# A change to a kernel

A Trainium2 kernel in raw Bass for eight cores. Each change is traced through the code before it is run; then its result is given, and at the end why.

## The inputs

From the reference program:

~~~python
kernel_name = 'mk_seq_postln_d1_jaxref_1024_76fb9e'
def setup_inputs(seed: int = 0):
    np.random.seed(seed)
    _w = jnp.asarray
    def _L0_attn_setup():
        import jax, jax.numpy as jnp
        import numpy as np
        N_HEADS = 16
        ROPE_BASE = 10000.0
        def _rope_tables(seq_len, d_head, dtype):
            inv_freq = 1.0 / ROPE_BASE ** (jnp.arange(0, d_head, 2, dtype=jnp.float32) / d_head)
            t = jnp.arange(seq_len, dtype=jnp.float32)
            freqs = t[:, None] * inv_freq[None, :]
            return (jnp.cos(freqs).astype(dtype), jnp.sin(freqs).astype(dtype))
        def _apply_rope(x, cos, sin):
            half = x.shape[-1] // 2
            x1, x2 = (x[..., :half], x[..., half:])
            return jnp.concatenate([x1 * cos - x2 * sin, x2 * cos + x1 * sin], axis=-1)
        key = jax.random.key(seed)
        k1, k2, k3 = jax.random.split(key, 3)
        d_model = 1024
        x = jax.random.normal(k1, (2, 2048, d_model), dtype=jnp.float32)
        w_qkv = jax.random.normal(k2, (d_model, 3 * d_model), dtype=jnp.float32) * d_model ** (-0.5)
        w_out = jax.random.normal(k3, (d_model, d_model), dtype=jnp.float32) * d_model ** (-0.5)
        return {'x': x, 'w_qkv': w_qkv, 'w_out': w_out}
    _L0_attn_in = _L0_attn_setup()
    def _L0_ffn_setup():
        import jax, jax.numpy as jnp
        import numpy as np
        HIDDEN = 1024
        INNER = 4096
        def _weight_quant(w):
            scale = 1.0 / jnp.clip(jnp.mean(jnp.abs(w)), 1e-05)
            wq = jnp.clip(jnp.round(w * scale), -1.0, 1.0) / scale
            return w + jax.lax.stop_gradient(wq - w)
        def _act_quant(x):
            scale = 127.0 / jnp.clip(jnp.max(jnp.abs(x), axis=-1, keepdims=True), 1e-05)
            xq = jnp.clip(jnp.round(x * scale), -128.0, 127.0) / scale
            return x + jax.lax.stop_gradient(xq - x)
        def _bitlinear(x, w):
            return jnp.einsum('bsi,oi->bso', _act_quant(x), _weight_quant(w))
        key = jax.random.key(seed)
        k0, k1, k2, k3 = jax.random.split(key, 4)
        x = jax.random.normal(k0, (4, 2048, HIDDEN), dtype=jnp.float32)
        w_gate = jax.random.normal(k1, (INNER, HIDDEN), dtype=jnp.float32) / np.sqrt(HIDDEN)
        w_up = jax.random.normal(k2, (INNER, HIDDEN), dtype=jnp.float32) / np.sqrt(HIDDEN)
        w_down = jax.random.normal(k3, (HIDDEN, INNER), dtype=jnp.float32) / np.sqrt(INNER)
        return {'x': x, 'w_gate': w_gate, 'w_up': w_up, 'w_down': w_down}
    _L0_ffn_in = _L0_ffn_setup()
    _d = {
        "L0_attn_x": _L0_attn_in["x"],
        "L0_attn_w_qkv": _L0_attn_in["w_qkv"],
        "L0_attn_w_out": _L0_attn_in["w_out"],
        "L0_ffn_w_gate": _L0_ffn_in["w_gate"],
        "L0_ffn_w_up": _L0_ffn_in["w_up"],
        "L0_ffn_w_down": _L0_ffn_in["w_down"],
    }
    _x0 = _d["L0_attn_x"]
    _d["L0_attn_x"] = jax.random.normal(jax.random.fold_in(jax.random.key(seed), 1), (8, 2048, 1024), dtype=_x0.dtype)
    del _x0
    return _d
~~~

## The kernel

This version passes the check below. Parts that the changes do not touch are left out, as marked.

~~~python
import contextlib
import numpy as np
import ml_dtypes
import concourse.bass as bass
import concourse.mybir as mybir
from concourse.bass_utils import run_bass_kernel_spmd
F32 = mybir.dt.float32
F16 = mybir.dt.float16
BF16 = mybir.dt.bfloat16
FP8 = mybir.dt.float8e4
AF = mybir.ActivationFunctionType
ALU = mybir.AluOpType
AXX = mybir.AxisListType.X
S = 2048
D = 1024
H = 16
DH = 64
NP = 8
INNER = 4096
NT = 16
NW = INNER * D
CSTAB = 25.0
UN = 2048
# ... lines 24 to 28 left out
RND16 = 1536.0
F8_STEP = 2.0 ** -9
# ... lines 31 to 34 left out
class Lane:
# ... lines 36 to 41 left out
    def need(self, after):
        want = []
        for tok in after:
            if tok is None:
                continue
            sem, val = tok
            if self.seen.get(sem.name, 0) >= val:
                continue
            self.seen[sem.name] = val
            want = [w for w in want if w[0].name != sem.name] + [tok]
        return want
    def do(self, fn, *after):
        self.n += 1
        self.q.append((fn, self.need(after), self.sem, 1))
        return (self.sem, self.n)
    def quiet(self, fn, *after):
        self.q.append((fn, self.need(after), None, 0))
    def dma(self, slot, out, in_, *after):
        slot.n += 16
        self.q.append((lambda e: e.dma_start(out=out, in_=in_),
                       self.need(after), slot.sem, 16))
        return (slot.sem, slot.n)
    def turn(self, slot, out, in_, *after):
        slot.n += 16
        self.q.append((lambda e: e.dma_start_transpose(out=out, in_=in_),
                       self.need(after), slot.sem, 16))
        return (slot.sem, slot.n)
    def emit(self, eng):
        for fn, want, sem, k in self.q:
            last = None
            if self.embed and want:
                last = want[-1]
                want = want[:-1]
            for s, v in want:
                eng.wait_ge(s, v)
            ins = fn(eng)
            if last is not None:
                ins.wait_op(last[0], last[1], "sem-ge")
            if sem is not None:
                ins.then_inc(sem, k)
class Slot:
# ... lines 83 to 85 left out
    def tok(self):
        return (self.sem, self.n)
def build_program():
    nc = bass.Bass("TRN2", target_bir_lowering=False)
    d_x = nc.dram_tensor("x", [S, D], F32, kind="ExternalInput").ap()
    d_xu = nc.dram_tensor("xu", [8, 128, UN], F32, kind="ExternalInput").ap()
    d_wqk = nc.dram_tensor("wqk", [8, 128, UN], F32, kind="ExternalInput").ap()
    d_wv = nc.dram_tensor("wv", [4, 128, UN], F32, kind="ExternalInput").ap()
    d_wo = nc.dram_tensor("wo", [4, 128, UN], F32, kind="ExternalInput").ap()
    d_wg = nc.dram_tensor("wg", [16, 128, UN], F32, kind="ExternalInput").ap()
    d_wu = nc.dram_tensor("wu", [16, 128, UN], F32, kind="ExternalInput").ap()
    d_wd = nc.dram_tensor("wd", [16, 128, UN], F32, kind="ExternalInput").ap()
    d_cst = nc.dram_tensor("cst", [128, NCST], F32, kind="ExternalInput").ap()
    d_pos = nc.dram_tensor("pos", [128, 512], F32, kind="ExternalInput").ap()
# ... lines 100 to 108 stand in the diff
        def sem(name):
            return es.enter_context(nc.semaphore(name))
        pe = Lane(sem("pe"), False)
        act = Lane(sem("act"), True)
        dve = Lane(sem("dve"), True)
        pool = Lane(sem("pool"), True)
        sp = Lane(sem("sp"), False)
        def slots(name, n):
            return [Slot(sem(f"{name}{i}")) for i in range(n)]
        place = {"n": 0}
        def at(name, off, shape, dt):
            place["n"] += 1
            size = int(np.prod(shape[1:])) * mybir.dt.size(dt)
            assert SB0 + off + size <= SBEND, (off, shape)
            t = nc.alloc_sbuf_tensor_at(f"{name}_{place['n']}", [shape[0], int(np.prod(shape[1:]))],
                                        dt, offset=SB0 + off)
            v = t[:]
            if len(shape) == 3:
                v = v.rearrange("p (a b) -> p a b", a=shape[1])
            if len(shape) == 4:
                v = v.rearrange("p (a b c) -> p a b c", a=shape[1], b=shape[2])
            return v
        K = 1024
        cst = at("cst", 0, [128, NCST], F32)
        ones = at("ones", 320, [128, 128], F32)
# ... lines 134 to 139 stand in the diff
        o_xT = O
        o_V = o_xT + 32 * K
        o_QK = o_V + 32 * K
        o_cs = o_QK + 24 * K
        o_E = o_cs + 8 * K
        o_LR = o_E + 10 * K
        o_ao = o_LR + 8 * K
        o_wqk = o_ao + 2 * K
        o_swp = o_wqk + 8 * K
        o_pb = o_swp + 8 * K
        o_ring = o_pb + 16 * K
        xT = at("xT", o_xT, [128, 8, S], BF16)
        V = at("V", o_V, [128, NT, H * DH], BF16)
        QK = [[at("QK", o_QK + (2 * b + w) * 4 * K, [128, S], BF16) for w in range(2)] for b in range(3)]
        cosT = at("cosT", o_cs, [128, S], BF16)
        sinT = at("sinT", o_cs + 4 * K, [128, S], BF16)
        E = [at("E", o_E + i * 2 * K, [128, 2, 512], BF16) for i in range(5)]
        Lb = [at("Lb", o_LR + i * 2 * K, [128, 512], F32) for i in range(2)]
        Rb = [at("Rb", o_LR + (2 + i) * 2 * K, [128, 512], F32) for i in range(2)]
        ao = [at("ao", o_ao + i * K, [128, 512], BF16) for i in range(2)]
        wqk = [at("wqk", o_wqk + i * 4 * K, [128, 8, 256], BF16) for i in range(2)]
        swp = [at("swp", o_swp + i * 4 * K, [128, S], BF16) for i in range(2)]
        wv = at("wv", o_pb, [128, 8, 1024], BF16)
        cmp_ = [at("cmp", o_pb + i * 4 * K, [128, UN], FP8) for i in range(2)]
        f8o = [at("f8o", o_pb + 8 * K + i * 2 * K, [128, UN], FP8) for i in range(4)]
        NR = 7
        ring = [at("ring", o_ring + i * 8 * K, [128, UN], F32) for i in range(NR)]
        tb = [at("tb", o_E + i * 2 * K, [128, 512], F32) for i in range(8)]
        tbb = [at("tbb", o_E + (16 + i) * K, [128, 512], BF16) for i in range(3)]
        TG = at("TG", o_xT, [128, 8, 4096], FP8)
        TD = at("TD", o_V, [128, 32, 1024], FP8)
        TU = at("TU", o_ring, [128, 8, 4096], FP8)
        wo = at("wo", o_wqk, [128, 8, 1024], BF16)
        h = at("h", o_QK, [128, 8, 512], F32)
        y2 = [at("y2", o_QK + 16 * K, [128, 1024], F32)]
        xqT = [at("xqT", o_cs + i * 2 * K, [128, 8, 128], BF16) for i in range(2)]
# ... lines 176 to 188 stand in the diff
        AV = [banks(f"av_{i}") for i in range(2)]
        SU = banks("su")
        PJ = banks("pj")
        G = [SC[0][:, i * 512:(i + 1) * 512] for i in range(2)]
        U = [SC[1][:, i * 512:(i + 1) * 512] for i in range(2)]
        DN = AV
        OP = PJ
        def c_(i):
            return cst[:, i:i + 1]
        for i, v in enumerate(CONST_VALS):
            nc.const_aps.register(F32, v, c_(3 + i))
        s_c = slots("sc", 4)
        t_cst = sp.dma(s_c[0], cst, d_cst)
        t_pos = sp.dma(s_c[1], tb[0], d_pos)
        t_one = sp.dma(s_c[3], ones, d_ones)
        s_ring = slots("rg", NR)
        free = [None] * NR
        pend = []
        def load(src, i):
            t = sp.dma(s_ring[i], ring[i], src, free[i])
            pend.append((i, t))
        def take():
            return pend.pop(0)
        src = [d_wqk[0], d_xu[0], d_xu[1]] + [d_wv[i] for i in range(4)]
        src += [d_xu[i] for i in range(2, 8)]
        kinds = ["qk", "x", "x"] + ["v"] * 4 + ["x"] * 6
        wsrc = [d_wg, d_wu, d_wd]
        NK = 4
        bg = []
        for m in range(3):
# ... lines 219 to 226 stand in the diff
        rest = bg[npre:]
        per = -(-len(rest) // 7)
        for c in range(7):
            if c + 2 < 8:
                k = next(k for k in range(len(rest)) if rest[k][0] != "B" or rest[k][2] < 16 - NK)
                seq += rest[:k] + [("qk", c + 2)]
                seq += rest[k:per]
# ... lines 234 to 249 stand in the diff
                load(allsrc[nload["n"]], i)
                nload["n"] += 1
        for i in range(NR):
            top_up(i)
        f_hi, f_lo = c_(0), c_(1)
        a1 = dve.do(lambda e: e.tensor_scalar(tb[1], tb[0], f_hi, 0.0, ALU.mult, ALU.add), t_cst, t_pos)
        a2 = dve.do(lambda e: e.scalar_tensor_tensor(tb[2], tb[0], f_lo, tb[1], ALU.mult, ALU.add), a1)
        a3 = dve.do(lambda e: e.tensor_scalar(tb[3], tb[2], INV2PI, RND32, ALU.mult, ALU.add), a2)
        a4 = dve.do(lambda e: e.tensor_scalar(tb[4], tb[3], -RND32, 0.0, ALU.add, ALU.add), a3)
        a5 = dve.do(lambda e: e.scalar_tensor_tensor(tb[5], tb[4], -TPI_HI, tb[2], ALU.mult, ALU.add), a4)
        a6 = dve.do(lambda e: e.scalar_tensor_tensor(tb[6], tb[4], -TPI_LO, tb[5], ALU.mult, ALU.add), a5)
        a7 = dve.do(lambda e: e.tensor_scalar(tb[7], tb[6], PI_CL, -PI_CL, ALU.min, ALU.max), a6)
        b1 = act.do(lambda e: e.activation(tbb[0], tb[7], AF.Sin), a7)
        b2 = act.do(lambda e: e.activation(tbb[1], tb[7], AF.Sin, scale=-1.0), a7)
        b3 = act.do(lambda e: e.activation(tb[1], tb[7], AF.Sin, scale=0.5), a7)
        a8 = dve.do(lambda e: e.tensor_tensor(tb[3], tb[1], tb[1], ALU.mult), b3)
        a9 = dve.do(lambda e: e.tensor_scalar(tbb[2], tb[3], -2.0, 1.0, ALU.mult, ALU.add), a8)
        s_t = slots("tb", 2)
        for k, tk in ((1, b2), (0, b1), (2, a9)):
            for q in range(4):
                pool.dma(s_t[0], d_tab[k][:, q * 512:(q + 1) * 512],
                         tbb[k][q * 32:(q + 1) * 32, :], tk)
        tt = s_t[0].tok()
        for b in range(4):
            pool.dma(s_t[1], cosT[b * 32:(b + 1) * 32, :], d_tab[2], tt)
            pool.dma(s_t[1], sinT[b * 32:(b + 1) * 32, :], d_tab[0 if b % 2 else 1], tt)
        t_tab = s_t[1].tok()
# ... lines 277 to 291 left out
        wqk_free = [None, None]
# ... lines 293 to 297 left out
        for kd in kinds:
            i, tk = take()
            if kd == "qk":
                t_wqk[0] = cast(wqk[0], i, tk)
            elif kd == "x":
                nb, hf = nx // 2, nx % 2
                nx += 1
                t_x[(nb, hf)] = cast(xT[:, hf * 4:hf * 4 + 4, nb * 512:(nb + 1) * 512], i, tk)
            else:
                n, hf = nv // 2, nv % 2
# ... lines 308 to 311 left out
        swp_free = [None] * 2
        qk_free = [None] * 3
        t_rope = {}
        fill = []
        def proj_group(c, w, nb, bk="pj"):
            B = PJ if bk == "pj" else SU
            out = []
            for kc in range(8):
                def one(kc=kc):
                    toks = []
                    if kc == 0:
                        while c not in t_wqk:
                            bg_item()
                        toks = [t_wqk[c], t_x[(nb, 0)], t_x[(nb, 1)], pj_free[bk]]
                    cuts = ((0, 128),) if c == 0 else ((0, 64), (64, 128))
                    for a, z in cuts:
                        fn = lambda e, a=a, z=z: e.matmul(
# ... lines 329 to 336 left out
                    dst = QK[c % 3][w][:, nb * 512:(nb + 1) * 512]
# ... lines 338 to 345 left out
        def rope(c, w, t2):
            X, W = QK[c % 3][w], swp[w]
# ... lines 348 to 361 left out
        def later(n, fn):
            todo.append((clock["n"] + n, fn))
# ... lines 364 to 380 left out
        def run_thr():
            while thr_due:
                m = thr_due.pop(0)
                if t_thr[m] is None:
                    thresholds(m)
        hold = {}
        t_wo = []
        t_thr = [None] * 3
        f8n = {"n": 0}
        s_f8 = slots("f8", 4)
        f8tok = [None] * 4
        cmp_free = [None, None]
        t_tern = [[], [], []]
        t_wvdone = {}
        def bg_item():
            u = seq.pop(0)
            i, tk = hold.pop((u[1], u[2])) if kept(u) else take()
            if u[0] == "qk":
                c = u[1]
                t_wqk[c] = dve.do(lambda e: e.tensor_copy(wqk[c % 2],
                                  ring[i].rearrange("p (a b) -> p a b", a=8)), tk, wqk_free[c % 2])
# ... lines 402 to 420 stand in the diff
                    later(2, lambda: top_up(i))
                if n == 15:
                    later(3, lambda: thr_due.append(m))
                return
            while t_thr[m] is None:
                if len(fill) % 8 == 0:
                    if m not in thr_due:
                        thr_due.append(m)
                    run_thr()
                else:
                    fill.pop(0)()
# ... lines 432 to 434 left out
            rs = wsc[:, m * 4:m * 4 + 1]
            t1 = dve.do(lambda e: e.tensor_scalar(cmp_[k], ring[i], rs, F8_STEP, ALU.mult, ALU.min, saturate=False),
                        tk, t_thr[m], cmp_free[k], t_wvdone["t"])
            t2 = dve.do(lambda e: e.tensor_scalar(f8o[k4], cmp_[k], -F8_STEP, 1.0 / F8_STEP,
                                                  ALU.max, ALU.mult, saturate=False),
                        t1, f8tok[k4])
            cmp_free[k] = t2
            free[i] = t2
            slot = s_f8[k4]
            f8tok[k4] = (slot.sem, slot.n + 16)
            t_tern[m].append(f8tok[k4])
            def store():
# ... lines 447 to 464 left out
        for nb in range(4):
# ... lines 466 to 469 left out
            for hf in range(2):
                for tq in range(4 * nb, 4 * nb + 4):
                    b = vn % 4
                    vn += 1
                    for kc in range(8):
                        fn = lambda e, kc=kc, b=b, tq=tq, hf=hf: e.matmul(
# ... lines 476 to 484 left out
                    dst = V[:, tq, hf * 512:(hf + 1) * 512]
                    sv = VB[b]
                    vb_free[b] = act.do(lambda e, dst=dst, sv=sv: e.activation(dst, sv, AF.Copy), t)
                    t_V[(tq, hf)] = vb_free[b]
# ... lines 489 to 495 left out
        SC = [t.rearrange("p (a b) -> p a b", a=2) for t in SC]
        LAG = 3
        NE = 5
        steps = [(c, j, kc) for c in range(NP) for j in range(4) for kc in range(4 * j + 4)]
        nstep = len(steps)
        t_exp = {}
        t_av = {}
        t_E = {}
        av_free = [None, None]
        su_free = pj_free["su"]
        r_free = [None, None]
        s_ao = slots("ao", 2)
        s_aop = slots("aop", 2)
        ao_last = [None, None]
        ao_tok = {}
        nfill = 0.0
# ... lines 512 to 518 stand in the diff
            c, j, kc = steps[s]
            r = kc - 4 * j
            lo = 128 * r if r > 0 else 0
            Q, Kt = QK[c % 3]
            out = SC[s % 2]
            toks = [t_rope[(c, 0)], t_rope[(c, 1)], t_exp.get(s - 2)]
            if s < 2:
                toks += [vb_free[2 * s], vb_free[2 * s + 1]]
            for hh in range(2):
                p0 = hh * 64
                fn = lambda e, p0=p0, hh=hh: e.matmul(
                    out[:, hh, lo:512], Kt[p0:p0 + 64, kc * 128:(kc + 1) * 128],
                    Q[p0:p0 + 64, j * 512 + lo:(j + 1) * 512], start=True, stop=True)
                if hh == 0:
                    pe.quiet(fn, *toks)
                else:
                    t = pe.do(fn)
            Et = E[s % NE]
            more = [t_av.get(s - NE)]
            if s < NE:
                more += [t_tabw]
            t2 = act.do(lambda e: e.activation(Et[:, :, lo:512], out[:, :, lo:512], AF.Exp,
                                               bias=c_(4), scale=0.125), t, *more)
            t_exp[s] = t2
# ... lines 543 to 548 left out
        def attend(s):
            c, j, kc = steps[s]
# ... lines 551 to 554 left out
            for what in range(2):
                for hh in range(2):
                    dst = (AV[n % 2], SU)[what][hh * 64:(hh + 1) * 64, lo:512]
                    w = (V[:, kc, (2 * c + hh) * 64:(2 * c + hh + 1) * 64], onesb)[what]
                    fn = lambda e, hh=hh, w=w, dst=dst: e.matmul(dst, w, E[s % NE][:, hh, lo:512],
                                                                 start=st_, stop=sp_)
                    toks = []
                    if what == 0 and hh == 0:
                        toks = [t_E[s], t_V[(kc, c // 4)], t_onb]
                        if kc == 0:
                            toks += [av_free[n % 2]]
                    if what == 1 and hh == 0 and kc == 0:
                        toks = [su_free]
                    if what == 1 and hh == 1:
                        t_av[s] = pe.do(fn)
                    else:
                        pe.quiet(fn, *toks)
            if sp_:
                finish_block(c, j, n, t_av[s])
        def finish_block(c, j, n, t):
# ... lines 575 to 577 left out
            e1 = act.do(lambda e: e.activation(Lb[p], SU, AF.Ln), t, *more)
            su_free = e1
            e2 = act.do(lambda e: e.activation(Rb[p], Lb[p], AF.Exp, scale=-1.0), e1, r_free[p])
            def norm():
                o = ao[p]
                n2 = dve.do(lambda e: e.tensor_tensor(o, AV[p], Rb[p], ALU.mult), e2, ao_last[p], *more)
                r_free[p] = n2
                av_free[p] = n2
# ... lines 586 to 600 stand in the diff
        aot_free = [None, None]
        xt_free = [None, None]
        t_in = {}
        def load_tile(t):
            p = t % 2
            q, sl = (sp, s_in) if t > 1 else (pool, s_inp)
            a = q.dma(sl[p], aot[p], d_aor.rearrange("c p s -> p c s")[:, :, t * 128:(t + 1) * 128],
                      aot_free[p], *[ao_tok[(c, t // 4)] for c in range(NP)])
            b = q.dma(sl[2 + p], xt[p], d_x[t * 128:(t + 1) * 128, :], xt_free[p])
            t_in[t] = (a, b)
        op_free = None
        s_xr = Slot(sem("xr"))
        s_hr = slots("hr", 4)
        xraw_free = [None]
        hraw_free = [None] * 4
        t_xraw = {}
        t_hraw = {}
        g_free = [None, None]
        u_free = [None, None]
        dn_free = [None, None]
        sg_free = [None, None]
        h_free = [None] * 8
# ... lines 623 to 629 stand in the diff
            return st[:, k:k + 1]
        def cols(t, i, n):
            k = (t % 5) * 36 + i
            return st[:, k:k + n]
        tk1 = {}
        t_y1 = {}
        t_xq = {}
        t_xqT = {}
# ... lines 638 to 651 stand in the diff
                    pe.quiet(fn, t_in[t][0], *t_wo, op_free)
                elif c < 7:
# ... lines 654 to 662 stand in the diff
                aot_free[p] = tm
                xt_free[p] = a
# ... lines 665 to 676 stand in the diff
            g = dve.do(lambda e: e.reciprocal(col(t, 18), col(t, 17)), f)
            dve.do(lambda e: e.tensor_tensor(col(t, 19), col(t, 17), gmean, ALU.mult))
# ... lines 679 to 684 stand in the diff
            xq_free = t_xraw[t] = sp.turn(s_xr, xraw, xq[0], t_xq[t], xraw_free[0])
        def xtrans(t):
            o = xqT[t % 2].rearrange("p a b -> p (a b)")
            t_xqT[t] = dve.do(lambda e: e.tensor_scalar(o, xraw.rearrange("p a b -> p (a b)"), -RND16, None, ALU.add),
                              t_xraw[t], xqT_free[t % 2])
            xraw_free[0] = t_xqT[t]
        def gateup(t, n):
            b = n % 2
            x_ = xqT[t % 2]
            for dst, W, wt in ((G[b], TG, t_w[0][n // 2]), (U[b], TU, t_w[1][n // 2])):
                fr = g_free[b] if dst is G[b] else u_free[b]
                for kc in range(8):
                    fn = lambda e, kc=kc, dst=dst, W=W: e.matmul(
# ... lines 698 to 704 stand in the diff
                        tm = pe.do(fn)
                if W is TG:
                    a = act.do(lambda e: e.activation(sg[b], G[b], AF.Silu, scale=col(t, 19)),
                               tm, t_hs[t], sg_free[b])
                    g_free[b] = a
                else:
                    if n == 7:
                        xqT_free[t % 2] = tm
                    c = dve.do(lambda e: e.tensor_tensor(h[:, n, :], U[b], sg[b], ALU.mult),
                               tm, a, h_free[n])
                    u_free[b] = c
                    sg_free[b] = c
                    t_h2[n] = dve.do(lambda e: e.tensor_reduce(col(t, 21 + n), h[:, n, :], AXX, ALU.max,
                                                               apply_absolute_value=True), c)
        def hquant(t):
            a = dve.do(lambda e: e.tensor_reduce(col(t, 29), cols(t, 21, 8), AXX, ALU.max), t_h2[7])
            b = dve.do(lambda e: e.tensor_scalar(col(t, 30), col(t, 29), col(t, 20), 1e-5,
                                                 ALU.mult, ALU.max), a, t_hs[t])
# ... lines 723 to 729 stand in the diff
                                                             bias=c_(6), scale=col(t, 32)),
# ... lines 731 to 799 stand in the diff
                c, j, kc = steps[s]
                if j == 0 and kc == 0:
                    while not all((c, w) in t_rope for w in range(2)):
                        if fill and len(fill) > 64 * (NP - 1 - c):
                            fill.pop(0)()
                        tick()
                    if c > 0:
# ... lines 807 to 809 left out
                while fill and nfill >= 1:
                    if s == skip:
                        break
                    nfill -= 1
                    fill.pop(0)()
                    if len(fill) % 8 == 0:
                        skip = s + 1
                        break
                if len(fill) % 8 == 0:
                    run_thr()
# ... lines 820 to 826 stand in the diff
                bgdone -= 1
# ... lines 828 to 860 stand in the diff
            sp.emit(e)
            for sl in s_out:
                if sl.n:
                    e.wait_ge(sl.sem, sl.n)
        @block.tensor
        def _(e):
# ... lines 867 to 877 left out
def _units(w, cols):
    kk, nn = w.shape
    per = UN // cols
    a = w.reshape(kk // 128 // per, per, 128, nn // cols, cols)
    a = a.transpose(3, 0, 2, 1, 4).reshape(-1, 128, UN)
    return np.ascontiguousarray(a)
def kernel(L0_attn_x, L0_attn_w_qkv, L0_attn_w_out, L0_ffn_w_gate, L0_ffn_w_up,
# ... lines 885 to 901 left out
    fr = np.tile(if64, 4)
# ... lines 903 to 921 left out
~~~

## The check

Each version is built for the chip and then run in the instruction-level simulator with its race detector on. The run must end, and the outputs must be finite and agree with the reference within bounds. A version can fail by a data race, a semaphore race, a deadlock, NaN or inf, wrong values, a read of memory that it has not written, or a refusal by the build. The simulator fills memory that was never written with NaN and refuses most reads of bytes that still belong to an earlier tile.

## Change 1, to the kernel above

~~~diff
--- before.py
+++ after.py
@@ -100,9 +100,10 @@
     d_ones = nc.dram_tensor("ones", [128, 128], F32, kind="ExternalInput").ap()
     d_out = nc.dram_tensor("out", [S, D], F32, kind="ExternalOutput").ap()
     d_tern = [nc.dram_tensor(f"tern{m}", [128, 16 * UN], FP8, kind="Internal").ap()
-              for m in range(3)]
+              for m in range(2)]
     d_aor = nc.dram_tensor("aor", [NP, 128, S], BF16, kind="Internal").ap()
-    d_rcp = nc.dram_tensor("rcp", [NP * 4, 1024], F32, kind="Internal").ap()
+    d_hq = nc.dram_tensor("hqs", [NT, 128, INNER], F16, kind="Internal").ap()
+    d_y1 = nc.dram_tensor("y1s", [NT, 128, D], F32, kind="Internal").ap()
     d_tab = nc.dram_tensor("tab", [3, 32, S], BF16, kind="Internal").ap()
     es = contextlib.ExitStack()
     with es:
@@ -134,6 +135,8 @@
         part = at("part", 832, [128, 3, 16], F32)
         wsc = at("wsc", 1024, [128, 16], F32)
         tiny = at("tiny", 1088, [128, 64], F32)
+        dsc = at("dsc", 64, [128, NT], F32)
+        st2 = at("st2", 128, [128, 40], F32)
         st = at("st", 1344, [128, 180], F32)
         onesb = at("onesb", 2080, [128, 64], BF16)
         O = 2208
@@ -176,13 +179,16 @@
         sg = [at("sg", o_cs + 4 * K + i * K, [128, 512], BF16) for i in range(2)]
         hq = at("hq", o_E, [128, 8, 512], F16)
         hqT = at("hqT", o_LR, [128, 32, 128], BF16)
-        y1 = [at("y1", o_pb + i * 4 * K, [128, 1024], F32) for i in range(4)]
+        y1 = [at("y1", o_pb + i * 4 * K, [128, 1024], F32) for i in range(2)]
+        yr = [at("yr", o_pb + (2 + i) * 4 * K, [128, 1024], F32) for i in range(2)]
         o_tail = o_ring + 32 * K
         xt = [at("xt", o_tail + i * 8 * K, [128, 1024], F32) for i in range(2)]
         aot = [at("aot", o_tail + 4 * K + i * 8 * K, [128, 8, 128], BF16) for i in range(2)]
         xq = [at("xq", o_tail + 6 * K, [128, 1024], F16)]
         xraw = at("xraw", o_tail + 14 * K, [128, 8, 128], F16)
         hraw = at("hraw", o_tail + 16 * K, [128, 32, 128], F16)
+        dstg = [at("dstg", o_tail + 16 * K, [128, UN], F32), at("dstg", o_LR, [128, UN], F32)]
+        dcmp = [at("dcmp", o_QK + 16 * K + i * 2 * K, [128, UN], FP8) for i in range(2)]
         def banks(name, n=1):
             return es.enter_context(nc.psum_tensor(name, [128, n * 512], F32))[:]
         SC = [banks(f"sc_{i}", 2) for i in range(2)]
@@ -219,8 +225,8 @@
             bg += [("A", m, i) for i in range(NK if m else 0, 16)]
             if m < 2:
                 bg += [("A", m + 1, i) for i in range(NK)]
-            bg += [("B", m, i) for i in range(16 - NK, 16)]
-            bg += [("B", m, i) for i in range(16 - NK)]
+                bg += [("B", m, i) for i in range(16 - NK, 16)]
+                bg += [("B", m, i) for i in range(16 - NK)]
         seq = [("qk", 1)]
         npre = 15
         seq += bg[:npre]
@@ -234,16 +240,14 @@
                 rest = rest[per:]
             else:
                 seq += rest
-        seq += [("wo", i) for i in range(4)]
         def kept(u):
             return u[0] == "B" and u[2] >= 16 - NK
         def src_of(u):
             if u[0] == "qk":
                 return d_wqk[u[1]]
-            if u[0] == "wo":
-                return d_wo[u[1]]
             return wsrc[u[1]][u[2]]
         allsrc = list(src) + [src_of(u) for u in seq if not kept(u)]
+        allsrc += [d_wo[i] for i in range(4)]
         nload = {"n": 0}
         def top_up(i):
             if nload["n"] < len(allsrc):
@@ -402,19 +406,12 @@
                 free[i] = t_wqk[c]
                 later(2, lambda: top_up(i))
                 return
-            if u[0] == "wo":
-                q = u[1]
-                t_wo.append(dve.do(lambda e: e.tensor_copy(wo[:, 2 * q:2 * q + 2, :],
-                                   ring[i].rearrange("p (a b) -> p a b", a=2)),
-                                   tk, *wqk_free, *swp_free))
-                free[i] = t_wo[-1]
-                return
             kind, m, n = u
             if kind == "A":
                 t = dve.do(lambda e: e.tensor_reduce(part[:, m, n:n + 1], ring[i], AXX, ALU.add,
                                                      apply_absolute_value=True), tk)
                 t_part[m] = t
-                if n >= 16 - NK:
+                if n >= 16 - NK and m < 2:
                     hold[(m, n)] = (i, t)
                 else:
                     free[i] = t
@@ -512,7 +509,7 @@
         for c in range(1, NP):
             fill += pair_proj(c)
         bgdone = 0.0
-        bgrate = (len(seq) - 4) / float(nstep - 41)
+        bgrate = len(seq) / float(nstep - 58)
         blk = {"n": 0}
         t_lastsc = None
         def scores(s):
@@ -586,15 +583,15 @@
                 def store():
                     q, sl = (sp, s_ao) if c < NP - 1 else (pool, s_aop)
                     ao_tok[(c, j)] = ao_last[p] = q.dma(sl[p], d_aor[c][:, j * 512:(j + 1) * 512], o, n2)
-                later(2 if c < NP - 1 else 4, store)
-            later(4, norm)
-        s_w = slots("w2", 12)
-        t_w = [[], [], []]
+                later(2, store)
+            later(4 if c < NP - 1 else 2, norm)
+        s_w = slots("w2", 8)
+        t_w = [[None] * 4, [None] * 4]
         def load_w(m, dst, cells, q, *after):
             n = cells // 4
-            t_w[m].append(sp.dma(s_w[4 * m + q], dst[:, n * q:n * (q + 1), :],
+            t_w[m][q] = sp.dma(s_w[4 * m + q], dst[:, n * q:n * (q + 1), :],
                                  d_tern[m][:, q * 8192:(q + 1) * 8192].rearrange(
-                                     "p (a b) -> p a b", a=n), *after, *t_tern[m]))
+                                     "p (a b) -> p a b", a=n), *after, *t_tern[m])
         s_in = slots("in", 4)
         s_inp = slots("inp", 4)
         s_out = slots("ot", 2)
@@ -623,7 +620,15 @@
         hq_free = [None] * 8
         xq_free = None
         xqT_free = [None, None]
-        y1_free = [[], [], [], []]
+        y1_free = [[], []]
+        yr_free = [None, None]
+        s_y1 = slots("y1", 2)
+        s_yr = slots("yr", 2)
+        s_hs = slots("hs", 4)
+        t_y1s = {}
+        t_yr = {}
+        t_hs_ = {}
+        LAGD = 4
         gmean, umean, dmean = wsc[:, 2:3], wsc[:, 6:7], wsc[:, 10:11]
         def col(t, i):
             k = (t % 5) * 36 + i
@@ -638,14 +643,18 @@
         t_hq = {}
         t_hqT = {}
         t_h2 = {}
+        bank_free = {}
+        def cols2(t, i, n):
+            k = (t % 2) * 20 + i
+            return st2[:, k:k + n]
         t_stat = {}
         t_dn = {}
         t_hs = {}
-        def outproj(t, hf):
+        def outproj(t, hf, cs=range(8)):
             nonlocal op_free
             p = t % 2
-            y = y1[t % 4]
-            for c in range(8):
+            y = y1[p]
+            for c in cs:
                 fn = lambda e, c=c: e.matmul(OP, aot[p][:, c, :], wo[:, c, hf * 512:(hf + 1) * 512],
                                              start=(c == 0), stop=(c == 7))
                 if c == 0:
@@ -654,9 +663,11 @@
                     pe.quiet(fn)
                 else:
                     tm = pe.do(fn)
+            if cs[-1] < 7:
+                return
             a = dve.do(lambda e: e.tensor_tensor(y[:, hf * 512:(hf + 1) * 512], OP,
                                                  xt[p][:, hf * 512:(hf + 1) * 512], ALU.add),
-                       tm, t_in[t][1], *y1_free[t % 4])
+                       tm, t_in[t][1], *y1_free[p])
             op_free = a
             b = dve.do(lambda e: e.bn_stats(cols(t, 6 * hf, 6), y[:, hf * 512:(hf + 1) * 512]), a)
             if hf == 1:
@@ -665,12 +676,16 @@
                 if t + 2 < NT:
                     load_tile(t + 2)
                 tk1[t] = dve.do(lambda e: e.bn_aggr(cols(t, 12, 2), cols(t, 0, 12)), b)
-        def norm1(t):
-            y = y1[t % 4]
-            a = act.do(lambda e: e.activation(col(t, 14), col(t, 13), AF.Sqrt, bias=c_(5)), tk1[t])
-            b = dve.do(lambda e: e.reciprocal(col(t, 15), col(t, 14)), a)
+        def norm1(t, early=False):
+            y = y1[t % 2]
+            if early:
+                a = act.do(lambda e: e.activation(col(t, 14), col(t, 13), AF.Ln, bias=c_(5)), tk1[t])
+                b = act.do(lambda e: e.activation(col(t, 15), col(t, 14), AF.Exp, scale=-0.5), a)
+            else:
+                a = act.do(lambda e: e.activation(col(t, 14), col(t, 13), AF.Sqrt, bias=c_(5)), tk1[t])
+                b = dve.do(lambda e: e.reciprocal(col(t, 15), col(t, 14)), a)
             c = dve.do(lambda e: e.tensor_scalar(y, y, col(t, 12), col(t, 15), ALU.subtract, ALU.mult), b)
-            t_y1[t] = c
+            t_y1s[t] = sp.dma(s_y1[t % 2], d_y1[t], y, c)
             d = dve.do(lambda e: e.tensor_reduce(col(t, 16), y, AXX, ALU.max, apply_absolute_value=True), c)
             f = dve.do(lambda e: e.tensor_scalar(col(t, 17), col(t, 16), 1e-5, 1.0 / 127.0,
                                                  ALU.max, ALU.mult), d)
@@ -679,6 +694,7 @@
             t_hs[t] = dve.do(lambda e: e.tensor_tensor(col(t, 20), col(t, 17), umean, ALU.mult))
             t_xq[t] = act.do(lambda e: e.activation(xq[0], y, AF.Identity, bias=c_(6), scale=col(t, 18)),
                              g, xq_free)
+            y1_free[t % 2] = [t_y1s[t], t_xq[t]]
             xturn(t)
         def xturn(t):
             nonlocal xq_free
@@ -698,7 +714,7 @@
                         dst, x_[:, kc, :], W[:, n, kc * 512:(kc + 1) * 512],
                         start=(kc == 0), stop=(kc == 7))
                     if kc == 0:
-                        pe.quiet(fn, t_xqT[t], wt, fr, *(end1 if t == 0 else ()))
+                        pe.quiet(fn, t_xqT[t], wt, fr)
                     elif kc < 7:
                         pe.quiet(fn)
                     else:
@@ -723,7 +739,7 @@
             c = dve.do(lambda e: e.reciprocal(col(t, 31), col(t, 30)), b)
             d = dve.do(lambda e: e.tensor_scalar(col(t, 32), col(t, 31), col(t, 20), 127.0,
                                                  ALU.mult, ALU.mult), c)
-            dve.do(lambda e: e.tensor_scalar(col(t, 33), col(t, 30), dmean, 1.0 / 127.0,
+            dve.do(lambda e: e.tensor_scalar(dsc[:, t:t + 1], col(t, 30), dmean, 1.0 / 127.0,
                                              ALU.mult, ALU.mult))
             for n in range(8):
                 t_hq[n] = act.do(lambda e, n=n: e.activation(hq[:, n, :], h[:, n, :], AF.Identity,
@@ -731,69 +747,140 @@
                                  d, hq_free[n])
                 h_free[n] = t_hq[n]
                 if n % 2 == 1:
-                    hturn(n // 2)
-        def hturn(g):
-            t_hraw[g] = sp.turn(s_hr[g], hraw[:, g * 8:(g + 1) * 8, :],
-                                hq[:, 2 * g:2 * g + 2, :].rearrange("p a b -> p (a b)"),
-                                t_hq[2 * g + 1], hraw_free[g])
-            hq_free[2 * g] = hq_free[2 * g + 1] = t_hraw[g]
-        def htrans(g):
+                    g = n // 2
+                    t_hs_[(t, g)] = sp.dma(s_hs[g], d_hq[t][:, g * 1024:(g + 1) * 1024],
+                                           hq[:, 2 * g:2 * g + 2, :].rearrange("p a b -> p (a b)"), t_hq[n])
+                    hq_free[n - 1] = hq_free[n] = t_hs_[(t, g)]
+        def hturn(t, g):
+            t_hraw[g] = sp.turn(s_hr[g], hraw[:, g * 8:(g + 1) * 8, :], d_hq[t][:, g * 1024:(g + 1) * 1024],
+                                t_hs_[(t, g)], hraw_free[g])
+        def yload(t):
+            t_yr[t] = sp.dma(s_yr[t % 2], yr[t % 2], d_y1[t], t_y1s[t], yr_free[t % 2])
+        def htrans(t, g):
             o = hqT[:, g * 8:(g + 1) * 8, :].rearrange("p a b -> p (a b)")
             r = hraw[:, g * 8:(g + 1) * 8, :].rearrange("p a b -> p (a b)")
-            t_hqT[g] = dve.do(lambda e: e.tensor_scalar(o, r, -RND16, None, ALU.add), t_hraw[g], t_dn.get("last"))
+            t_hqT[g] = dve.do(lambda e: e.tensor_scalar(o, r, -RND16, None, ALU.add), t_hraw[g], t_dn.get(g))
             hraw_free[g] = t_hqT[g]
-        def down(t):
-            for kc in range(32):
-                for hf in range(2):
-                    fn = lambda e, kc=kc, hf=hf: e.matmul(
-                        DN[hf], hqT[:, kc, :], TD[:, kc, hf * 512:(hf + 1) * 512],
-                        start=(kc == 0), stop=(kc == 31))
-                    if kc == 31 and hf == 1:
-                        tm = pe.do(fn)
-                    else:
-                        pe.quiet(fn, *([t_hqT[kc // 8], t_w[2][kc // 8], dn_free[hf]] if kc % 8 == 0 else ()))
-            t_dn["last"] = tm
-            y = y1[t % 4]
+            if t + 1 < NT:
+                hturn(t + 1, g)
+        def down(t, banks_, last=False):
+            order = [(kc, hf) for kc in range(32) for hf in range(2)]
+            if last:
+                order = [(kc, hf) for hf in range(2) for kc in range(32)]
+            tm = [None, None]
+            for kc, hf in order:
+                fn = lambda e, kc=kc, hf=hf: e.matmul(
+                    banks_[hf], hqT[:, kc, :], TD[:, kc, hf * 512:(hf + 1) * 512],
+                    start=(kc == 0), stop=(kc == 31))
+                toks = []
+                if kc % 8 == 0:
+                    toks = [t_hqT[kc // 8], bank_free.get(id(banks_[hf]))]
+                if kc % 2 == 0:
+                    toks.append(t_td[kc // 2])
+                if kc % 8 == 7 and (hf == 1 or kc == 31):
+                    want = pe.need(toks)
+                    assert not want
+                    t_ = pe.do(fn)
+                    if hf == 1:
+                        t_dn[kc // 8] = t_
+                    if kc == 31:
+                        tm[hf] = t_
+                else:
+                    pe.quiet(fn, *toks)
+            return tm
+        def evac(t, banks_, tm):
+            y = yr[t % 2]
             o = y2[0]
             for hf in range(2):
                 sl = slice(hf * 512, (hf + 1) * 512)
                 a = dve.do(lambda e, sl=sl, hf=hf: e.scalar_tensor_tensor(
-                    o[:, sl], DN[hf], col(t, 33), y[:, sl], ALU.mult, ALU.add),
-                    tm, t_y1[t], s_out[0].tok())
-                dn_free[hf] = a
-                b = dve.do(lambda e, sl=sl, hf=hf: e.bn_stats(cols(t, 6 * hf, 6), o[:, sl]), a)
-            y1_free[t % 4] = [a]
-            t_stat[t] = dve.do(lambda e: e.bn_aggr(cols(t, 12, 2), cols(t, 0, 12)), b)
+                    o[:, sl], banks_[hf], dsc[:, t:t + 1], y[:, sl], ALU.mult, ALU.add),
+                    tm[hf], t_yr[t], s_out[0].tok())
+                bank_free[id(banks_[hf])] = a
+                b = dve.do(lambda e, sl=sl, hf=hf: e.bn_stats(cols2(t, 6 * hf, 6), o[:, sl]), a)
+            yr_free[t % 2] = a
+            t_stat[t] = dve.do(lambda e: e.bn_aggr(cols2(t, 12, 2), cols2(t, 0, 12)), b)
         def norm2(t):
             o = y2[0]
-            a = act.do(lambda e: e.activation(col(t, 14), col(t, 13), AF.Sqrt, bias=c_(5)), t_stat[t])
-            b = dve.do(lambda e: e.reciprocal(col(t, 15), col(t, 14)), a)
-            c = dve.do(lambda e: e.tensor_scalar(o, o, col(t, 12), col(t, 15), ALU.subtract, ALU.mult), b)
-            sp.dma(s_out[0], d_out[t * 128:(t + 1) * 128, :], o, c)
-        stage = {"n": 0}
+            a = act.do(lambda e: e.activation(cols2(t, 14, 1), cols2(t, 13, 1), AF.Sqrt, bias=c_(5)), t_stat[t])
+            b = dve.do(lambda e: e.reciprocal(cols2(t, 15, 1), cols2(t, 14, 1)), a)
+            for hf in range(2):
+                sl = slice(hf * 512, (hf + 1) * 512)
+                c = dve.do(lambda e, sl=sl: e.tensor_scalar(o[:, sl], o[:, sl], cols2(t, 12, 1), cols2(t, 15, 1),
+                                                            ALU.subtract, ALU.mult), b)
+                sp.dma(s_out[0], d_out[t * 128:(t + 1) * 128, sl], o[:, sl], c)
+        s_ds = slots("ds", 2)
+        t_ds = {}
+        ds_free = [None, None]
+        dcmp_free = [None, None]
+        t_td = {}
+        t_op = {}
+        def dload(i):
+            t_ds[i] = sp.dma(s_ds[i % 2], dstg[i % 2], d_wd[i], ds_free[i % 2])
+        def dunit(i, step):
+            k = i % 2
+            if step == 0:
+                rs = wsc[:, 8:9]
+                t_op[i] = dve.do(lambda e: e.tensor_scalar(dcmp[k], dstg[k], rs, F8_STEP, ALU.mult, ALU.min,
+                                                           saturate=False), t_ds[i], t_thr[2], dcmp_free[k])
+                ds_free[k] = t_op[i]
+                if i + 2 < 16:
+                    dload(i + 2)
+            else:
+                o = TD[:, 2 * i:2 * i + 2, :].rearrange("p a b -> p (a b)")
+                t_td[i] = dcmp_free[k] = dve.do(lambda e: e.tensor_scalar(o, dcmp[k], -F8_STEP, 1.0 / F8_STEP,
+                                                                          ALU.max, ALU.mult, saturate=False),
+                                                t_op[i], end1[0])
+        stage = {"tg": 0, "tu": 0, "wo": 0, "in": 0}
+        wo_in = []
+        def tu(q):
+            load_w(1, TU, 8, q, free[q])
+        def put_wo(q):
+            i, tk = wo_in[q]
+            t_wo.append(dve.do(lambda e: e.tensor_copy(wo[:, 2 * q:2 * q + 2, :],
+                                                       ring[i].rearrange("p (a b) -> p a b", a=2)),
+                               tk, *wqk_free, *swp_free))
+            free[i] = t_wo[-1]
+            if i < 4:
+                tu(i)
         def last_pair(s):
             nonlocal op_free, xq_free
-            if stage["n"] == 0 and not fill:
-                stage["n"] = 1
+            if not stage["tg"] and not fill:
+                stage["tg"] = 1
                 for q in range(4):
-                    later(1 + 6 * q, lambda q=q: load_w(0, TG, 8, q, wqk_free[(NP - 1) % 2]))
-            if stage["n"] == 1 and not seq:
-                stage["n"] = 2
+                    later(1 + 4 * q, lambda q=q: load_w(0, TG, 8, q, wqk_free[(NP - 1) % 2]))
+            if not stage["tu"] and not seq and t_thr[2] is not None:
+                stage["tu"] = 1
+                wo_in.extend(take() for q in range(4))
+                held = [i for i, tk in wo_in]
+                for n, q in enumerate(q for q in range(4) if q not in held):
+                    later(2 + 3 * n, lambda q=q: tu(q))
+            if stage["tu"] and not stage["wo"] and all((NP - 1, w) in t_rope for w in range(2)):
+                stage["wo"] = 1
                 for q in range(4):
-                    load_w(1, TU, 8, q, *free[0:4])
+                    later(1 + q, lambda q=q: put_wo(q))
+            if stage["wo"] and not stage["in"] and len(t_wo) == 4 and (NP - 1, 0) in ao_tok:
+                stage["in"] = 1
                 xt_free[:] = [free[4], free[5]]
                 aot_free[:] = [free[4], free[5]]
                 xq_free = free[4]
                 xraw_free[0] = free[5]
-                hraw_free[:] = [free[6]] * 4
-                y1_free[:] = [[cmp_free[0]], [cmp_free[1]], [f8tok[0], f8tok[1]], [f8tok[2], f8tok[3]]]
+                ds_free[0] = free[6]
+                y1_free[:] = [[cmp_free[0]], [cmp_free[1]]]
+                yr_free[:] = [None, None]
                 op_free = pj_free["pj"]
-            if stage["n"] == 2 and (NP - 1, 0) in ao_tok:
-                stage["n"] = 3
                 load_tile(0)
                 load_tile(1)
-                for i in range(4):
-                    later(9 + 2 * i, lambda i=i: outproj(i // 2, i % 2))
+                n = 8
+                for t in range(2):
+                    for hf in range(2):
+                        for a in range(2):
+                            later(n, lambda t=t, hf=hf, a=a: outproj(t, hf, range(4 * a, 4 * a + 4)))
+                            n += 1
+                    if t == 0:
+                        later(n, lambda: norm1(0, True))
+                later(n + 6, lambda: xtrans(0))
+                later(n + 6, lambda: norm1(1, True))
         skip = -1
         for s in range(nstep + LAG):
             if s < nstep:
@@ -820,7 +907,7 @@
             if s >= LAG:
                 attend(s - LAG)
             tick()
-            if s < nstep and c >= NP - 2:
+            if c >= NP - 2:
                 last_pair(s)
             bgdone += bgrate
             while seq and bgdone >= 1:
@@ -828,33 +915,60 @@
                 bg_item()
         end1 = [(pe.sem, pe.n), (act.sem, act.n)]
         flush()
-        dn_free[:] = av_free
-        norm1(0)
-        xtrans(0)
-        norm1(1)
-        for q in range(4):
-            load_w(2, TD, 32, q, *end1)
-        for t in range(NT + 1):
-            if t + 2 < NT:
-                outproj(t + 2, 0)
-            for n in range(8):
-                if t < NT:
+        assert 0 in t_xqT and 1 in t_xq
+        ds_free[1] = r_free[1]
+        g_free[:] = [t_exp[nstep - 2]] * 2
+        u_free[:] = [t_exp[nstep - 1]] * 2
+        bank_free[id(DN[0])], bank_free[id(DN[1])] = av_free
+        dload(0)
+        dload(1)
+        for t in range(NT + LAGD):
+            td = t - LAGD
+            if t < NT:
+                if t + 2 < NT:
+                    outproj(t + 2, 0)
+                if t == LAGD - 1:
+                    pass
+                if td >= 0:
+                    yload(td)
+                for n in range(8):
                     gateup(t, n)
-                if n == 1 and t + 2 < NT:
-                    outproj(t + 2, 1)
-                if t >= 1 and n % 2 == 0:
-                    htrans(n // 2)
-                if n == 3 and t >= 2:
-                    norm2(t - 2)
-                if n == 7 and t + 1 < NT:
-                    xtrans(t + 1)
-                if n == 7 and t + 2 < NT:
-                    norm1(t + 2)
-            if t < NT:
+                    if t < LAGD:
+                        dunit(4 * t + n // 2, n % 2)
+                    if n == 1 and t + 2 < NT:
+                        outproj(t + 2, 1)
+                    if td >= 0 and n % 2 == 0:
+                        htrans(td, n // 2)
+                    if n == 3 and td >= 1:
+                        norm2(td - 1)
+                    if n == 7 and t + 1 < NT:
+                        xtrans(t + 1)
+                    if n == 7 and t + 2 < NT:
+                        norm1(t + 2)
+                if t == LAGD - 1:
+                    for g in range(4):
+                        hraw_free[g] = t_op[14]
+                        hturn(0, g)
                 hquant(t)
-            if t >= 1:
-                down(t - 1)
-        norm2(NT - 1)
+                if td >= 0:
+                    tm = down(td, DN)
+                    if t + 1 < NT:
+                        evac(td, DN, tm)
+                    else:
+                        held = (td, DN, tm)
+            else:
+                B = DN if (t - NT) % 2 else G
+                if t == NT:
+                    bank_free[id(G[0])], bank_free[id(G[1])] = g_free
+                yload(td)
+                for g in range(4):
+                    htrans(td, g)
+                tm = down(td, B, td == NT - 1)
+                evac(*held)
+                norm2(held[0])
+                held = (td, B, tm)
+        evac(*held)
+        norm2(held[0])
         block = es.enter_context(nc.Block())
         @block.sync
         def _(e):
~~~

### Trace

1. Inventory, in diff order.
- `d_tern` shrinks to 2; `d_rcp` goes; DRAM `d_hq` and `d_y1` appear.
- New small tiles: `dsc` at 64 and `st2` at 128.
- `y1` has 2 copies and `yr` takes the other 8 KiB. `dstg` and `dcmp` overlay old areas.
- `bg` loses the B units of m=2. `wo` leaves `seq` and goes to the end of `allsrc`. `hold` applies only for m<2. `bgrate` changes.
- Delays of `norm` and `store` change; `t_w` is indexed by q.
- `outproj` is split by `cs`; `norm1` gets an Ln/Exp form and stores y1; `gateup` drops `end1`.
- `hquant` stores hq to DRAM; `hturn`, `htrans`, `down`, `evac`, `norm2` are rewritten with LAGD=4.
- `dunit` quantises w_down straight into `TD`; `last_pair` and the main loop are new.

2. Small tiles. `dsc` is 16*4 bytes, 64..128; `st2` is 160 bytes, 128..288; `ones` starts at 320. `cst` occupies NCST*4 bytes from 0, and the NCST line is left out. Printed literal indices reach column 6 (28 bytes). `cols2` tops out at 20+16=36, inside `st2`.

3. Sequence. `bg` = 36+32+12 = 80; 15 go first, the rest is 65, and per = 10. Trips c=0..5 take 60 and c=6 takes 5, so `next` never meets an empty list. `seq` is 1+15+65+6 = 87. qk(c) sits near 16+11(c-2). If 16 items were already used, the rate is 71/262 = 0.27, placing qk(7) near step 207. Pair 5's projections are forced by step 200, so `wqk_free[1]` is current. For qk(4): about step 85 against 80. Narrow, but ordered.

4. Does `take()` four times return the wo loads? The last A unit schedules `later(2, top_up)`, while thresholds follow `later(3, ...)`, and the stage demands `t_thr[2] is not None`. All earlier entries are consumed, so `pend` holds exactly the four wo units.

5. `TU` quarter q is 8 KiB, equal to ring[q]. Quarters not in `held` load behind `free[q]`. A held slot below 4 loads only after `put_wo` sets `free[i] = t_wo[-1]`. The m=1 ternary stores precede A(2,4..15), so their tokens come from issued DMAs. `wo` waits for `*wqk_free, *swp_free`.

6. Tail overlays. ring[4] holds xt[0], aot[0], xq; ring[5] holds xt[1], aot[1], xraw; ring[6] is `dstg[0]`. Their guards `free[4]`, `free[5]`, `free[6]` are read only when `len(t_wo) == 4`, so a wo unit held there is covered.

7. `dstg[1]` covers all of Lb/Rb. `r_free[1]` is block 31's norm on VectorE. It waits for e2, which read Lb[1], and follows block 30's norm. The parity line of `p` is left out; `AV[p]` next to `AV[n % 2]` agrees. Good.

8. `yr` overlays f8o with `yr_free` None. Could a ternary store still be reading? SP already waited for every `t_tern[0]` and `t_tern[1]` in `load_w`, and `yload` is later on SP. `y1[0]` and `y1[1]` overlay cmp behind `cmp_free`.

9. `dcmp` sits on QK[2], last used by pair 5; VectorE's later norm waits cover those PE reads. `y2` shares the bytes, but evac(0) is at t=4 after unit 15 (t=3, n=7) and waits for `tm`, a PE token behind `down`'s wait for `t_td[15]`.

10. `TD` over V: step 1 waits for `end1[0]`, whose count includes `t_av[319]`. Unit i fills cells 2i, 2i+1; `down` waits for `t_td[kc // 2]` at each even kc, indices 0..15. The `assert not want` is met with kc odd, where `toks` is empty.

11. Removed `end1` in `gateup(0)`: G is SC[0], last read by exp 318 (`nstep - 2`); U is SC[1], exp 319. Both are waited for through `g_free` and `u_free`. h and hq writes follow a PE token later than the reads of QK and E. sg over sinT follows PE work that waited for `t_rope`.

12. Early tiles. At about step 291 `stage["in"]` fires. outproj(0) has delays 8..11, norm1(0) 12, outproj(1) 12..15, then xtrans(0) before norm1(1) at 22. Does norm1(1)'s transpose overwrite xraw early? It waits for `xraw_free[0]`, set by xtrans(0) if equal delays keep list order; the tick body is left out. OP's group is split, yet no other PJ writer stands between. exp(-0.5*ln(var+eps)) is the reciprocal root, and the second activation waits for the first.

13. y1 reuse: outproj(t+2) at trip t waits for `[t_y1s[t], t_xq[t]]`; the reduction reading y is on VectorE, and `t_xq[t]` follows it through the waits of `f` and `g`. The `dsc` column is separate per tile, so LAGD=4 is harmless to the five-deep `st`.

14. Hidden path. `t_hs_` gates both the transpose and hq reuse. At t=3 `hraw_free[g] = t_op[14]`, the last reader of dstg[0]. dstg[1] is last read by unit 15 on VectorE, before htrans writes hqT there. For t=4, htrans(0,g) issues hturn(1,g), whose store came at t=1. All transposes stay on SP, avoiding the two-stream corruption the Trainium skill's DMA page warns of. The source is now DRAM; the data is fp16 and the destination is SBUF, as that page requires.

15. Semaphores. norm2 puts two DMAs on `s_out[0]`; the skill's DMA page warns about partial counts, but `tok()` waits for the full sum, and no wait names the intermediate value. s_hs, s_y1, s_yr, s_hr, s_ds each reissue only after a chain containing the preceding wait.

16. Drain. t=15 holds (11, DN). t=16 uses G behind `g_free`, then evac(11) frees DN. t=17 uses DN, then evac(12); t=18 G; t=19 DN with `last`, where tm[0] is set at kc=31 of hf 0. yload(13) waits for evac(11), yload(14) for evac(12). hturn stops at 15. y2 is rewritten only after norm2's outputs.

17. Queue cycles: SP's TU loads wait for VectorE casts whose ring loads are already queued. load_tile(2) waits for outproj(0), queued earlier on PE. Pool's tile loads need only j=0 stores. No cycle appears.

18. Forecast: a pass. The riskiest access is the h transpose into hraw over dstg[0], closed by `hraw_free[g] = t_op[14]`. Residual doubt lies in the hidden NCST, the tick order and the DRAM-source transpose in the builder.

Verdict before the run: it passes the check (chance of passing: 77 in 100).

### Result

The version passed the check. It also gave the right result on a Trainium2 chip.

## Why change 1 passed

A near version failed with a data race:

~~~text
RaceCondition: Single-core race (core 0)
READ(xraw_81_123) without proper synchronization with prior op WRITE(xraw_81_123) that updates xr to 32, but this READ only waited on xr >= 16. The prior op is SDMA packets on HWDGE queue of SP (qSPDynamicHW) engines 0,1,2,3,4,5,6,7,8,9,10,11,12,13,14,15 (#174 on engine 0).
Prior Instruction I-445 :  SP DmaTransposeAnt out=[dt.float16@xraw_81_123_set:[[1024, 128], [128, 8], [1, 128]]] in=[dt.float16@xq_80_122_set:[[1024, 128], [1, 1024]]] tile_src_rows=16 tile_src_cols=128  update:S[xr]+=16
[cut]
~~~

From that version to this one:

~~~diff
--- before.py
+++ after.py
@@ -878,6 +878,8 @@
                             later(n, lambda t=t, hf=hf, a=a: outproj(t, hf, range(4 * a, 4 * a + 4)))
                             n += 1
-                    later(n, lambda t=t: norm1(t, True))
-                later(n + 8, lambda: xtrans(0))
+                    if t == 0:
+                        later(n, lambda: norm1(0, True))
+                later(n + 6, lambda: xtrans(0))
+                later(n + 6, lambda: norm1(1, True))
         skip = -1
         for s in range(nstep + LAG):
~~~

The tightest place is the single `xraw`, refilled before the main loop by tile 1 while tile 0 may still be in it. `xturn` issues `sp.turn(s_xr, xraw, xq[0], t_xq[t], xraw_free[0])`, and that free token is a Python value taken when the call is made. Only `xtrans` renews it, by `xraw_free[0] = t_xqT[t]`.

In the near version both early `norm1` calls, at delays 12 and 16, came before `xtrans(0)` at 24. The second transpose therefore carried the old `free[5]` token. It raised `xr` to 32, while `xtrans(0)` waited only for tile 0's value of 16. That is the message: a READ of `xraw` that "only waited on xr >= 16" against a WRITE "that updates xr to 32". I-445 is likely tile 1's transpose.

Here `later(n + 6, lambda: xtrans(0))` is queued before `later(n + 6, lambda: norm1(1, True))`, both at 22. Tile 1's transpose then waits for VectorE's read of tile 0. Calls of equal delay must run in list order; the tick body is not printed, but the pass fits that order. The rule comes from the code and the message: the refill must be recorded after the reader whose token it waits for.

The trace in hindsight. The forecast was right. Step 12 decided it: it asked whether `norm1(1)` overwrites `xraw` early and named the token set by `xtrans(0)`, leaving equal-delay order to the left-out tick body. The result settles that doubt, for the simulator and the one chip run, along with the hidden NCST and the transpose from a DRAM source.

Recounted: `bg` is 80, `seq` is 87, the early delays are 8 to 11, 12, 12 to 15 and 22.

Step 3 rests on a guess, 16 items used before `bgrate` is set. Step 7 rests on the unprinted line for `p`. Step 18 ranked the `hraw` transpose as riskiest; the near run shows that `xraw` was the place that broke.

To carry over. When work on a single-copy buffer is moved into delayed callbacks, check that each refill is recorded after the reader that updates its free token, since a token taken earlier silently names an older use.
